# A change to a kernel

A Trainium2 kernel in raw Bass. Each change is traced through the code before it is run; then its result is given, and at the end why.

## The inputs

From the reference program:

~~~python
kernel_name = 'mk_seq_preln_d1_jaxref_r4_3d0f44'
_drawn_inputs = setup_inputs
def setup_inputs(seed: int=0):
    np.random.seed(seed)
    _w = jnp.asarray
    def _L0_attn_setup():
        import jax, jax.numpy as jnp
        import numpy as np
        HIDDEN = 1024
        NUM_HEADS = 32
        HEAD_DIM = HIDDEN // NUM_HEADS
        def _fp8_roundtrip(x):
            return x.astype(jnp.float8_e4m3fn).astype(jnp.float32)
        key = jax.random.key(seed)
        ks = jax.random.split(key, 10)
        B, S = (2, 1024)
        hidden_states = jax.random.normal(ks[0], (B, S, HIDDEN), dtype=jnp.float32)
        scale = 0.02
        def lin(kw, kb):
            w = jax.random.normal(kw, (HIDDEN, HIDDEN), dtype=jnp.float32) * scale
            b = jax.random.normal(kb, (HIDDEN,), dtype=jnp.float32) * scale
            return (w, b)
        wq, bq = lin(ks[1], ks[2])
        wk, bk = lin(ks[3], ks[4])
        wv, bv = lin(ks[5], ks[6])
        wl, bl = lin(ks[7], ks[8])
        wq, bq = (_fp8_roundtrip(wq), _fp8_roundtrip(bq))
        wk, bk = (_fp8_roundtrip(wk), _fp8_roundtrip(bk))
        wv, bv = (_fp8_roundtrip(wv), _fp8_roundtrip(bv))
        return {'hidden_states': hidden_states, 'wq': wq, 'bq': bq, 'wk': wk, 'bk': bk, 'wv': wv, 'bv': bv, 'wl': wl, 'bl': bl}
    _L0_attn_in = _L0_attn_setup()
    def _L0_ffn_setup():
        import jax, jax.numpy as jnp
        import numpy as np
        B, S, D_IN, D_OUT = (2, 512, 1024, 1024)
        E, K, R = (8, 2, 16)
        SCALING = 32.0 / 16.0
        key = jax.random.key(seed)
        ks = jax.random.split(key, 6)
        x = jax.random.normal(ks[0], (B, S, D_IN), dtype=jnp.float32)
        gate_w = jax.random.normal(ks[1], (E, D_IN), dtype=jnp.float32) * 0.02
        base_w = jax.random.normal(ks[2], (D_OUT, D_IN), dtype=jnp.float32) * 0.02
        base_b = jax.random.normal(ks[3], (D_OUT,), dtype=jnp.float32) * 0.02
        lora_A = jax.random.normal(ks[4], (E, R, D_IN), dtype=jnp.float32) * 0.02
        lora_B = jax.random.normal(ks[5], (E, D_OUT, R), dtype=jnp.float32) * 0.02
        return {'x': x, 'gate_w': gate_w, 'base_w': base_w, 'base_b': base_b, 'lora_A': lora_A, 'lora_B': lora_B}
    _L0_ffn_in = _L0_ffn_setup()
    _d = {'L0_attn_hidden_states': _L0_attn_in['hidden_states'], 'L0_attn_wq': _L0_attn_in['wq'], 'L0_attn_bq': _L0_attn_in['bq'], 'L0_attn_wk': _L0_attn_in['wk'], 'L0_attn_bk': _L0_attn_in['bk'], 'L0_attn_wv': _L0_attn_in['wv'], 'L0_attn_bv': _L0_attn_in['bv'], 'L0_attn_wl': _L0_attn_in['wl'], 'L0_attn_bl': _L0_attn_in['bl'], 'L0_ffn_gate_w': _L0_ffn_in['gate_w'], 'L0_ffn_base_w': _L0_ffn_in['base_w'], 'L0_ffn_base_b': _L0_ffn_in['base_b'], 'L0_ffn_lora_A': _L0_ffn_in['lora_A'], 'L0_ffn_lora_B': _L0_ffn_in['lora_B']}
    _x0 = _d['L0_attn_hidden_states']
    _d['L0_attn_hidden_states'] = jax.random.normal(jax.random.fold_in(jax.random.key(seed), 1), (2, 2048, 1024), dtype=_x0.dtype)
    del _x0
    return _d
def setup_inputs(seed=0):
    import zlib
    import numpy as np
    out = dict(_drawn_inputs(seed))
    spreads = {}
    factors = {'L0_attn_bq': 31.796, 'L0_attn_bk': 25.72, 'L0_attn_bv': 8.0, 'L0_ffn_base_b': 3.589}
    for name, (base, spread) in spreads.items():
        noise = np.random.default_rng([zlib.crc32(name.encode()), seed]).standard_normal(out[name].shape)
        drawn = base * np.exp(spread * noise) if base else spread * noise
        out[name] = jnp.asarray(drawn.astype(out[name].dtype))
    for name, factor in factors.items():
        out[name] = (out[name] * factor).astype(out[name].dtype)
    return out
~~~

## The kernel

This version passes the check below. Parts that the changes do not touch are left out, as marked.

~~~python
from contextlib import ExitStack
import concourse.bass as bass
from concourse import mybir
P = 128
QD = 32
NQ = P // QD
HID = 1024
HEADS = 32
HD = HID // HEADS
assert HD == QD and HEADS == QD
KC = HID // P
HALF = 512
NB = HID // HALF
EXPERTS = 8
RANK = 16
ER = EXPERTS * RANK
AG = ER + EXPERTS
LORA_SCALING = 32.0 / 16.0
LN_EPS = 1e-5
X_SCALE_EXP = 8
W_SCALE_EXP = 14
A_SCALE_EXP = 14
SCORE_SCALE = 1.0 / float(HD) ** 0.5
ALU = mybir.AluOpType
ACT = mybir.ActivationFunctionType
AX = mybir.AxisListType
F32 = mybir.dt.float32
F16 = mybir.dt.float16
I32 = mybir.dt.int32
U32 = mybir.dt.uint32
RMAX = bass.bass_isa.ReduceOp.max
GROUPS = ("k", "q", "v", "base")
MATRICES = ("ag", "q", "k", "v", "base")
AG_, A_, B_, V_, BASE_ = range(len(MATRICES))
def block_kernel(nc, x, wT, agT, lora_b, biases, out):
    T = x.shape[0] // P
    with ExitStack() as ctx:
        def sb(name, shape, dt=F32):
            return ctx.enter_context(nc.sbuf_tensor(name, shape, dt))
        def ps(name, shape, dt=F32):
            return ctx.enter_context(nc.psum_tensor(name, shape, dt))
        def sem(name):
            return ctx.enter_context(nc.semaphore(name))
        w_hi = {g: sb(f"w_hi_{g}", [P, KC, HID], F16) for g in ("k", "q")}
        w_lo = {g: sb(f"w_lo_{g}", [P, KC, HID], F16) for g in ("k", "q")}
        v_parts = sb("v_parts", [P, 2, KC, HID], F16)
        base_parts = sb("base_parts", [P, KC, 2, HID], F16)
        w_hi["v"], w_lo["v"] = v_parts[:, 0, :, :], v_parts[:, 1, :, :]
        w_hi["base"], w_lo["base"] = base_parts[:, :, 0, :], base_parts[:, :, 1, :]
# ... lines 50 to 81 left out
        NG = len(MATRICES)
# ... lines 83 to 99 left out
        acc_to_a = sb("acc_to_a", [P, 3])
        block_diag_len = QD * P
        work = sb("work", [P, block_diag_len + 10 * HID])
        at = [0]
        def carve(n):
            at[0] += n
            return work[:, at[0] - n:at[0]]
        stage = work[:, 0:KC * HID].rearrange("p (k n) -> p k n", k=KC)
        diag = carve(block_diag_len).bitcast(F16).rearrange("p (t a c) -> p t a c", t=QD, a=2)
        soft = carve(HID)
        res = carve(HID)
        x1 = carve(HID)
        y = carve(HID)
        assert at[0] == KC * HID
        ld = carve(HID)
        xn = carve(HID)
        ev = carve(HID)
        moving_parts = carve(HID).bitcast(F16).rearrange("p (t a c) -> p t a c", t=QD, a=2)
        turned = carve(HID)
        spread_parts = carve(HID).bitcast(F16).rearrange("p (t a c) -> p t a c", t=QD, a=2)
        ag_stage = work[:, at[0] - 3 * HID:at[0] - 3 * HID + KC * AG].rearrange("p (k n) -> p k n", k=KC)
        assert KC * AG <= 2 * HID
        q_stage = v_parts[:, :, :, :].rearrange("p a k n -> p (a k n)").bitcast(F32).rearrange(
            "p (k n) -> p k n", k=KC)
        base_slots = base_parts[:, :, :, :].rearrange("p k a n -> p (k a n)").bitcast(F32).rearrange(
            "p (k n) -> p k n", k=KC)
        HK = KC // 2
        SHIFT = 3
        staged = {MATRICES[A_]: [stage[:, k, :] for k in range(KC)],
                  "ag": [ag_stage[:, k, :] for k in range(KC)],
                  MATRICES[B_]: [q_stage[:, k, :] for k in range(KC)],
                  "v": [stage[:, k, :] for k in range(KC)],
                  "base": [base_slots[:, SHIFT + k, :] if k < KC - SHIFT else stage[:, k, :] for k in range(KC)]}
        order = {g: [*range(KC)] if g in ("ag", "base") else [*range(HK, KC), *range(HK)] for g in MATRICES}
        lo_flag_int = sb("lo_flag_int", [P, 1], I32)
        x_hi = sb("x_hi", [P, KC, P], F16)
# ... lines 136 to 138 left out
        row_hi = sb("row_hi", [P, HID], F16)
# ... lines 140 to 155 left out
        attn_ps = ps("attn_ps", [P, HID])
# ... lines 157 to 178 left out
        diag_zero = sem("diag_zero")
# ... lines 180 to 188 left out
        row_summed = sem("row_summed")
# ... lines 190 to 196 left out
        row1_lo = sem("row1_lo")
        xhi_ready = sem("xhi_ready")
        xlo_ready = sem("xlo_ready")
# ... lines 200 to 208 left out
        a_hi_ready = sem("a_hi_ready")
        b_hi_ready = sem("b_hi_ready")
        v_hi_ready = sem("v_hi_ready")
        p_hi_ready = sem("p_hi_ready")
        a_lo_ready = sem("a_lo_ready")
# ... lines 214 to 216 left out
        adiag_ready = sem("adiag_ready")
        vdiag_ready = sem("vdiag_ready")
# ... lines 219 to 226 left out
        ctx_acc = sem("ctx_acc")
        ctx_turned = sem("ctx_turned")
# ... lines 229 to 235 left out
        row2_lo = sem("row2_lo")
        x2hi_ready = sem("x2hi_ready")
# ... lines 238 to 251 left out
        lowt_ready = sem("lowt_ready")
        base_acc = sem("base_acc")
        base_free = sem("base_free")
        block = ctx.enter_context(nc.Block())
        FIRST, SECOND = MATRICES[A_], MATRICES[B_]
        turned3 = turned.rearrange("p (t c) -> p t c", t=QD)
        A_ACT, A_DVE = (0, 1), (2, 3)
        V_ACT, V_DVE = (0, 1, 2), (3,)
        def spread_quadrant(copy, g, ready):
            s = slice(g * QD, (g + 1) * QD)
            copy(diag[s, :, :, s], spread_parts[s, :, :, :]).then_inc(ready, 1)
        A_STEPS = 9
        act_hi = {"ag": 6, "k": 6, "q": 6, "v": KC, "base": KC}
        act_before = {g: sum(act_hi[m] for m in MATRICES[:j]) for j, g in enumerate(MATRICES)}
        n_split = NG * KC
        def rows(ap, t):
            return ap[bass.ds(t * P, P), :]
        def pipeline(eng, step, tail):
            step(0, prev=False, nxt=True)
            with eng.Fori(1, T - 1) as t:
                step(t, prev=True, nxt=True)
            step(T - 1, prev=True, nxt=False)
            tail(T)
        @block.sync
        def _(sp):
            sp.dma_start(ld, rows(x, 0)).then_inc(ld_loaded, 16)
            def turn1_hi(t):
                sp.wait_ge(row1_hi, t + 1)
                sp.dma_start_transpose(x_hi[:, :, :], row_hi[:, :]).then_inc(xhi_ready, 16)
            def turn1_lo(t):
                sp.wait_ge(row1_lo, t + 1)
                sp.dma_start_transpose(x_lo[:, :, :], row_lo[:, :]).then_inc(xlo_ready, 16)
            def turn2_hi(p):
                sp.wait_ge(row2_hi, p + 1)
                sp.dma_start_transpose(x2_hi[:, :, :], row_hi[:, :]).then_inc(x2hi_ready, 16)
            def turn2_lo(p):
                sp.wait_ge(row2_lo, p + 1)
                sp.dma_start_transpose(x2_lo[:, :, :], row_lo[:, :]).then_inc(x2lo_ready, 16)
            def load(g):
                src = wT[GROUPS.index(g)]
                for k in order[g]:
                    if g == "v":
                        sp.wait_ge(w_lo_done, A_ * KC + order[FIRST].index(k) + 1)
                    elif g == "base" and k >= KC - SHIFT:
                        sp.wait_ge(w_lo_done, V_ * KC + order["v"].index(k) + 1)
                    sp.dma_start(staged[g][k], src[k * P:(k + 1) * P, :]).then_inc(w_loaded[g][k], 16)
            sp.dma_start(ag_stage, agT.rearrange("(k p) n -> p k n", p=P)).then_inc(ag_loaded, 16)
            load(FIRST)
            turn1_hi(0)
            turn1_lo(0)
            load(SECOND)
            for g in MATRICES[1:]:
                b = GROUPS.index(g)
                sp.dma_start(bias[g][:, :], biases[b:b + 1, :].to_broadcast([P, HID])).then_inc(const_loaded, 16)
            sp.dma_start(lora_up[:, :], lora_b).then_inc(const_loaded, 16)
            sp.wait_ge(xn_ready0, 1)
            sp.dma_start(ld, rows(x, 1)).then_inc(ld_loaded, 16)
            load("v")
            load("base")
            def step(t, prev, nxt):
                if prev:
                    sp.wait_ge(x1_ready, t)
                    sp.dma_start(res, rows(x, t)).then_inc(res_loaded, 16)
                    turn2_hi(t - 1)
                if prev:
                    turn2_lo(t - 1)
                if t + 2 < T:
                    sp.wait_ge(centred, t + 1)
                    sp.dma_start(ld, rows(x, t + 2)).then_inc(ld_loaded, 16)
                if nxt:
                    sp.wait_ge(v_acc, 2 * t + 2)
                    turn1_hi(t + 1)
                    turn1_lo(t + 1)
                if prev:
                    sp.wait_ge(base_free, 2 * t + 2)
                    sp.dma_start(rows(out, t - 1), y).then_inc(y_stored, 16)
                else:
                    sp.wait_ge(w_lo_done, n_split)
                    sp.dma_start(res, rows(x, 0)).then_inc(res_loaded, 16)
            step(0, prev=False, nxt=True)
            for t in range(1, T - 1):
# ... lines 333 to 335 left out
            turn2_lo(T - 1)
            sp.wait_ge(base_free, 2 * T + 2)
            sp.dma_start(rows(out, T - 1), y).then_inc(y_stored, 16)
            sp.wait_ge(y_stored, 16 * (T + 1))
        @block.gpsimd
        def _(pool):
            nc.gpsimd.memset(ident[:, :], 0.0).then_inc(ident_zero, 1)
            pool.wait_ge(ident_zero, 1)
            nc.gpsimd.affine_select(out=ident[:, :], in_=ident[:, :], compare_op=ALU.not_equal, fill=1.0, base=0,
                                    pattern=[[-1, P]], channel_multiplier=1).then_inc(consts_set, 1)
            for e in range(EXPERTS):
                nc.gpsimd.memset(expert_no[:, e:e + 1], float(e)).then_inc(consts_set, 1)
            nc.gpsimd.memset(eps_sum[:, :], HID * LN_EPS).then_inc(consts_set, 1)
            nc.gpsimd.memset(pow_half[:, :], -0.5).then_inc(consts_set, 1)
            nc.gpsimd.memset(x_scale[:, :], 2.0 ** X_SCALE_EXP * float(HID) ** 0.5).then_inc(consts_set, 1)
            pool.wait_ge(consts_set, EXPERTS + 4)
            def row_root(t):
                pool.wait_ge(squared, t)
                nc.gpsimd.tensor_tensor(var1[:, :], square_sum[:, :], eps_sum[:, :], ALU.add).then_inc(var_ready1, 1)
                pool.wait_ge(var_ready1, t)
                nc.gpsimd.tensor_tensor(root1[:, :], var1[:, :], pow_half[:, :], ALU.pow).then_inc(root_ready1, 1)
                pool.wait_ge(root_ready1, t)
                nc.gpsimd.tensor_tensor(rstd1[:, :], root1[:, :], x_scale[:, :], ALU.mult).then_inc(rstd_ready1, 1)
            def root(t, var_done, rstd_done):
                pool.wait_ge(var_done, t + 1)
                nc.gpsimd.tensor_tensor(rstd2[:, :], var2[:, :], pow_half[:, :], ALU.pow).then_inc(rstd_done, 1)
            def second_lo(t):
                pool.wait_ge(b_hi_ready, t + 1)
                nc.gpsimd.tensor_tensor(moving_parts[:, :, 1, :], turned3, moving_parts[:, :, 0, :],
                                        ALU.subtract).then_inc(b_lo_ready, 1)
            def v_low(t):
                pool.wait_ge(v_hi_ready, t + 1)
                nc.gpsimd.tensor_tensor(spread_parts[:, :, 1, :], turned3, spread_parts[:, :, 0, :],
                                        ALU.subtract).then_inc(v_lo_ready, 1)
            def base_bias(p):
                pool.wait_ge(xn2_ready, p + 1)
                nc.gpsimd.tensor_tensor(x1, x1, bias["base"][:, :], ALU.add).then_inc(x1_biased, 1)
            def matrix_max(j):
                pool.wait_ge(max_part, j + 1)
                nc.gpsimd.partition_all_reduce(w_max[:, j:j + 1], w_part_max[:, j:j + 1], P, RMAX).then_inc(max_all, 1)
            root(0, var_ready0, rstd_ready0)
            for j in range(BASE_):
                matrix_max(j)
            pool.drain()
            pool.wait_ge(w_lo_done, BASE_ * KC)
            nc.gpsimd.memset(work[:, 0:block_diag_len], 0.0).then_inc(diag_zero, 1)
            pool.wait_ge(const_loaded, 16 * (len(GROUPS) + 1))
            def step(t, prev, nxt):
                if prev:
                    root(t - 1, var_ready2, rstd_ready2)
                if nxt:
                    row_root(t + 1)
                second_lo(t)
                v_low(t)
                if prev:
                    base_bias(t - 1)
                else:
                    pool.wait_ge(lo_flagged, 1)
                    nc.gpsimd.partition_all_reduce(lo_flag_all[:, :], lo_flag[:, :], P, RMAX).then_inc(lo_reduced, 1)
                    matrix_max(BASE_)
            def tail(t):
                root(t - 1, var_ready2, rstd_ready2)
                base_bias(t - 1)
            pipeline(pool, step, tail)
        @block.scalar
        def _(act):
            magnitudes = [part[:, :, :].rearrange("p k n -> p (k n)") for part in (x2_hi, x2_lo)]
            def sums(g):
                j = MATRICES.index(g)
                for i, k in enumerate(order[g]):
                    if g == "ag":
                        act.wait_ge(ag_loaded, 16)
                    else:
                        act.wait_ge(w_loaded[g][k], 16)
                    n = j * KC + i
                    if n >= 2:
                        act.wait_ge(sum_chunk, n - 1)
                    nc.scalar.activation(magnitudes[n % 2][:, 0:staged[g][k].shape[-1]], staged[g][k], ACT.Abs,
                                         accum_out=w_chunk_sum[:, j, k:k + 1]).then_inc(sum_chunk, 1)
            def high_parts(g, hi):
                j = MATRICES.index(g)
                act.wait_ge(scale_ready, j + 1)
                for k in order[g][:act_hi[g]]:
                    if g == "base" and k >= SHIFT:
                        act.wait_ge(w_lo_done, BASE_ * KC + k - SHIFT + 1)
                    nc.scalar.activation(hi[:, k, :], staged[g][k], ACT.Copy,
                                         scale=w_scale[:, j:j + 1]).then_inc(w_hi_act, 1)
            act.wait_ge(xn_ready0, 1)
            nc.scalar.copy(row_hi[:, :], xn).then_inc(row1_hi, 1)
            sums("ag")
            sums(FIRST)
# ... lines 427 to 430 left out
            sums("v")
            act.wait_ge(const_loaded, 16 * (len(GROUPS) + 1))
            for i in range(3):
                nc.scalar.activation(ev, biases_sb[:, i, :], ACT.Abs,
# ... lines 435 to 441 left out
            def row2_high(p, turned_before):
                act.wait_ge(xn2_ready, p + 1)
                act.wait_ge(xhi_ready, turned_before)
                nc.scalar.copy(row_hi[:, :], xn).then_inc(row2_hi, 1)
            def centre(t, prev):
                act.wait_ge(ld_loaded, 16 * (t + 1))
                if prev:
                    act.wait_ge(x2hi_ready, 16 * (t - 1))
                else:
                    act.wait_ge(xhi_ready, 16)
                nc.scalar.activation(row_hi[:, :], ld, ACT.Copy, accum_out=row_sum[:, :]).then_inc(row_summed, 1)
                act.wait_ge(row_summed, t)
                nc.scalar.mul(neg_mean[:, :], row_sum[:, :], -1.0 / HID).then_inc(mean_ready, 1)
                act.wait_ge(mean_ready, t)
                if prev:
                    act.wait_ge(row2_lo, t - 1)
                else:
                    act.wait_ge(row1_lo, 1)
                nc.scalar.activation(xn, ld, ACT.Identity, bias=neg_mean[:, 0:1]).then_inc(centred, 1)
                act.wait_ge(centred, t)
                nc.scalar.activation(row_hi[:, :], xn, ACT.Square, accum_out=square_sum[:, :]).then_inc(squared, 1)
            def row1_high(t):
                act.wait_ge(rstd_ready1, t)
                nc.scalar.activation(row_hi[:, :], xn, ACT.Copy, scale=rstd1[:, 0:1]).then_inc(row1_hi, 1)
            def gate_exp(p):
                act.wait_ge(gap_ready, p + 1)
                nc.scalar.activation(e2[:, :], gap[:, :], ACT.Exp).then_inc(e2_ready, 1)
            def low_copy(p):
                act.wait_ge(low_turned, p + 1)
                nc.scalar.copy(low[:, :], low_ps[:, 2 * P:3 * P]).then_inc(lowt_ready, 1)
            def step(t, prev, nxt):
                if prev:
                    row2_high(t - 1, 16 * (t + 1))
                act.wait_ge(at_ready, t + 1)
                if prev:
                    act.wait_ge(vdiag_ready, NQ * t)
                nc.scalar.copy(spread_parts[:, :, 0, :], turned3).then_inc(a_hi_ready, 1)
                if not prev:
                    act.wait_ge(diag_zero, 1)
                else:
                    act.wait_ge(ctx_acc, t)
                act.wait_ge(a_lo_ready, t + 1)
                for g in A_ACT:
                    spread_quadrant(nc.scalar.copy, g, adiag_ready)
                if nxt:
                    centre(t + 1, prev)
                act.wait_ge(bt_ready, t + 1)
                nc.scalar.copy(moving_parts[:, :, 0, :], turned3).then_inc(b_hi_ready, 1)
                if nxt:
                    row1_high(t + 1)
                if not prev:
                    sums("base")
                act.wait_ge(vt_ready, t + 1)
                act.wait_ge(adiag_ready, NQ * (t + 1))
                nc.scalar.copy(spread_parts[:, :, 0, :], turned3).then_inc(v_hi_ready, 1)
                if prev:
                    gate_exp(t - 1)
                act.wait_ge(shifted, t + 1)
                nc.scalar.activation(soft, soft, ACT.Exp, scale=score_undo[:, 0:1]).then_inc(exped, 1)
                act.wait_ge(v_lo_ready, t + 1)
                act.wait_ge(scored, t + 1)
                spread_quadrant(nc.scalar.copy, V_ACT[0], vdiag_ready)
                if prev:
                    low_copy(t - 1)
                act.wait_ge(pt_ready, t + 1)
                nc.scalar.copy(moving_parts[:, :, 0, :], turned3).then_inc(p_hi_ready, 1)
                for g in V_ACT[1:]:
                    spread_quadrant(nc.scalar.copy, g, vdiag_ready)
                if not prev:
                    high_parts("base", w_hi["base"])
            def tail(t):
                row2_high(t - 1, 16 * t)
                gate_exp(t - 1)
                low_copy(t - 1)
            pipeline(act, step, tail)
        @block.vector
        def _(dve):
# ... lines 519 to 555 left out
            def lora_scaling():
                nc.vector.tensor_tensor(lora_scale0[:, :], w_undo[:, AG_:AG_ + 1], w_scale[:, BASE_:BASE_ + 1],
                                        ALU.mult).then_inc(lora_scaled, 1)
                dve.wait_ge(lora_scaled, 1)
                nc.vector.tensor_scalar(lora_scale[:, :], lora_scale0[:, :], 2.0 ** X_SCALE_EXP * LORA_SCALING,
                                        None, ALU.mult).then_inc(lora_scaled, 1)
                dve.wait_ge(lora_scaled, 2)
            def flag_low_parts():
                dve.wait_ge(lo_squared, 1)
                nc.vector.tensor_reduce(lo_top[:, :], low_ps[:, 0:P], AX.X, ALU.max,
                                        apply_absolute_value=True).then_inc(lo_step, 1)
                dve.wait_ge(lo_step, 1)
                nc.vector.tensor_scalar(lo_flag[:, :], lo_top[:, :], 0.0, None, ALU.not_equal).then_inc(lo_flagged, 1)
            def publish_flag():
                dve.wait_ge(lo_reduced, 1)
                nc.vector.tensor_copy(lo_flag_int[:, :], lo_flag_all[:, :]).then_inc(flag_ready, 1)
            def ln_stats(t, i, src, mean_done, var_done):
                for h in range(2):
                    nc.vector.bn_stats(stats[:, i, h, :], src[:, h * HALF:(h + 1) * HALF])
                dve.drain()
                nc.vector.bn_aggr(mv[:, i, :], stats[:, i, :, :].rearrange("p a b -> p (a b)")).then_inc(mean_done, 1)
                dve.wait_ge(mean_done, t + 1)
                nc.vector.tensor_scalar(var2[:, :], mv[:, i, 1:2], 2.0 ** (-2 * X_SCALE_EXP),
                                        LN_EPS * 2.0 ** (-2 * X_SCALE_EXP), ALU.mult, ALU.add).then_inc(var_done, 1)
            def normalise(t, i, src, rstd_done, ready):
                dve.wait_ge(rstd_done, t + 1)
                nc.vector.tensor_scalar(xn, src, mv[:, i, 0:1], rstd2[:, 0:1], ALU.subtract, ALU.mult).then_inc(ready, 1)
            a_steps = [0]
            def a_next(instruction):
                instruction.then_inc(a_step, 1)
                a_steps[0] += 1
                dve.wait_ge(a_step, a_steps[0])
# ... lines 588 to 604 left out
            def add_bias(t, n, g, bank, acc_done, biased):
                dve.wait_ge(acc_done, 2 * t + n + 1)
                i = MATRICES.index(g) - A_
                s = slice(n * HALF, (n + 1) * HALF)
                nc.vector.scalar_tensor_tensor(out=ev[:, s], in0=acc[bank][:, :], scalar=acc_to_a[:, i:i + 1],
                                               in1=bias[g][:, s], op0=ALU.mult, op1=ALU.add).then_inc(biased, 1)
# ... lines 611 to 614 left out
            dve.wait_ge(row1_hi, 1)
            nc.vector.tensor_tensor(row_lo[:, :], xn, row_hi[:, :], ALU.subtract).then_inc(row1_lo, 1)
            scale("ag")
            scale(FIRST)
# ... lines 619 to 623 left out
            attention_scales()
            dve.wait_ge(const_loaded, 16 * (len(GROUPS) + 1))
            dve.wait_ge(consts_set, EXPERTS + 4)
            def gate_top(p):
                dve.wait_ge(ag_acc, p + 1)
                nc.vector.tensor_scalar(logits[:, :], low_ps[:, ER:AG], w_undo[:, AG_:AG_ + 1], None,
                                        ALU.mult)
                dve.drain()
                nc.vector.max(best[:, :], logits[:, :]).then_inc(best_ready, 1)
                dve.wait_ge(best_ready, p + 1)
                nc.vector.tensor_tensor(gap[:, :], best[:, 1:2], best[:, 0:1], ALU.subtract).then_inc(gap_ready, 1)
# ... lines 635 to 658 left out
            def finish(p, n):
                s = slice(n * HALF, (n + 1) * HALF)
                if n == 0:
                    dve.wait_ge(x1_biased, p + 1)
                    dve.wait_ge(y_stored, 16 * (p + 1))
                dve.wait_ge(base_acc, 2 * p + n + 1)
                nc.vector.scalar_tensor_tensor(out=y[:, s], in0=dense_acc[n][:, :], scalar=w_undo[:, BASE_:BASE_ + 1],
                                               in1=x1[:, s], op0=ALU.mult, op1=ALU.add).then_inc(base_free, 1)
            def attention_end(p):
                dve.wait_ge(ctx_acc, p + 1)
                dve.wait_ge(p_lo_ready, p + 1)
                nc.vector.transpose(turned.rearrange("p (h d) -> p h d", h=HEADS),
                                    attn_ps[:, :].rearrange("p (t h) -> p h t", t=QD)).then_inc(ctx_turned, 1)
                dve.wait_ge(ctx_turned, p + 1)
                dve.wait_ge(res_loaded, 16 * (p + 1))
                dve.wait_ge(base_free, 2 * p + 2)
                nc.vector.scalar_tensor_tensor(out=x1, in0=turned, scalar=ctx_undo[:, 0:1], in1=res, op0=ALU.mult,
                                               op1=ALU.add).then_inc(x1_ready, 1)
                dve.wait_ge(x1_ready, p + 1)
                ln_stats(p, 1, x1, mean_ready2, var_ready2)
            def norm2(p, rows_before):
                dve.wait_ge(row1_lo, rows_before)
                normalise(p, 1, x1, rstd_ready2, xn2_ready)
            def row2_low(p):
                dve.wait_ge(row2_hi, p + 1)
                dve.wait_ge(xlo_ready, 16 * (p + 2))
                nc.vector.tensor_tensor(row_lo[:, :], xn, row_hi[:, :], ALU.subtract).then_inc(row2_lo, 1)
            def row1_low(t, prev):
                dve.wait_ge(row1_hi, t + 1)
                if prev:
                    dve.wait_ge(x2lo_ready, 16 * (t - 1))
                else:
                    dve.wait_ge(xlo_ready, 16)
                nc.vector.scalar_tensor_tensor(out=row_lo[:, :], in0=xn, scalar=rstd1[:, 0:1], in1=row_hi[:, :],
                                               op0=ALU.mult, op1=ALU.subtract).then_inc(row1_lo, 1)
            def turn_first(t):
                dve.wait_ge(a_biased, 2 * t + 2)
                nc.vector.transpose(turned.rearrange("p (t h) -> p h t", t=QD), ev_heads).then_inc(at_ready, 1)
            def first_low(t):
                dve.wait_ge(a_hi_ready, t + 1)
                nc.vector.tensor_tensor(spread_parts[:, :, 1, :], turned3, spread_parts[:, :, 0, :],
                                        ALU.subtract).then_inc(a_lo_ready, 1)
            def step(t, prev, nxt):
                if prev:
                    dve.wait_ge(vt_ready, t)
                    add_bias(t, 0, FIRST, 0, a_acc, a_biased)
                    attention_end(t - 1)
# ... lines 706 to 710 left out
                    row2_low(t - 1)
                    first_low(t)
                else:
                    first_low(t)
                    dve.wait_ge(at_ready, 1)
                    add_bias(t, 0, SECOND, 2, b_acc, b_biased)
                if not prev:
                    dve.wait_ge(diag_zero, 1)
                dve.wait_ge(a_lo_ready, t + 1)
                for g in A_DVE:
                    spread_quadrant(nc.vector.tensor_copy, g, adiag_ready)
                add_bias(t, 1, SECOND, 0, b_acc, b_biased)
                dve.wait_ge(b_biased, 2 * t + 2)
                dve.wait_ge(a_lo_ready, t + 1)
                nc.vector.transpose(turned.rearrange("p (t h) -> p h t", t=QD), ev_heads).then_inc(bt_ready, 1)
                dve.wait_ge(bt_ready, t + 1)
                add_bias(t, 0, "v", 1, v_acc, v_biased)
# ... lines 728 to 731 left out
                dve.wait_ge(b_lo_ready, t + 1)
                nc.vector.transpose(turned.rearrange("p (t d) -> p d t", t=QD),
                                    ev.rearrange("p (h d) -> p d h", h=HEADS)).then_inc(vt_ready, 1)
                if prev:
                    gate_top(t - 1)
# ... lines 737 to 751 left out
                dve.wait_ge(inv_ready, t + 1)
                if not prev:
                    publish_flag()
                nc.vector.scalar_tensor_tensor(out=s3, in0=s3, scalar=2.0 ** A_SCALE_EXP,
                                               in1=inv[:, :].unsqueeze(2).to_broadcast([P, QD, QD]), op0=ALU.mult,
                                               op1=ALU.mult).then_inc(prob_ready, 1)
                dve.wait_ge(prob_ready, t + 1)
                dve.wait_ge(v_lo_ready, t + 1)
                nc.vector.transpose(turned, soft).then_inc(pt_ready, 1)
                for g in V_DVE:
                    spread_quadrant(nc.vector.tensor_copy, g, vdiag_ready)
                dve.wait_ge(p_hi_ready, t + 1)
                nc.vector.tensor_tensor(moving_parts[:, :, 1, :], turned3, moving_parts[:, :, 0, :],
                                        ALU.subtract).then_inc(p_lo_ready, 1)
                if prev:
                    finish(t - 1, 0)
                    finish(t - 1, 1)
                else:
                    scale("base")
                    split("base", w_hi["base"], w_lo["base"])
                    dve.wait_ge(undo_ready, NG)
                    lora_scaling()
            def tail(t):
                attention_end(t - 1)
                norm2(t - 1, t)
                dve.wait_ge(row2_hi, t)
                nc.vector.tensor_tensor(row_lo[:, :], xn, row_hi[:, :], ALU.subtract).then_inc(row2_lo, 1)
                gate_top(t - 1)
                gate_rest(t - 1)
                finish(t - 1, 0)
                finish(t - 1, 1)
# ... lines 783 to 789 left out
        def _(pe):
            pe.wait_ge(consts_set, EXPERTS + 4)
            def project(g, n, bank, done, any_low):
                cols = slice(n * HALF, (n + 1) * HALF)
# ... lines 794 to 803 left out
                for k in range(KC):
                    mm = nc.tensor.matmul(dst, x_lo[:, k, :], w_hi[g][:, k, cols], start=False, stop=(k == KC - 1))
                mm.then_inc(done, 1)
            def square_low_parts(g):
                for k in range(KC):
                    for c in range(HID // P):
                        part = w_lo[g][:, k, c * P:(c + 1) * P]
                        mm = nc.tensor.matmul(low_ps[:, 0:P], part, part, start=(g == FIRST and k == 0 and c == 0),
                                              stop=(g == "v" and k == KC - 1 and c == HID // P - 1))
                if g == "v":
                    mm.then_inc(lo_squared, 1)
            terms = ((0, 0), (0, 1), (1, 0))
            def attend(done):
                for i in range(QD):
                    for n, (spread_part, moving_part) in enumerate(terms):
                        mm = nc.tensor.matmul(attn_ps[:, i * QD:(i + 1) * QD], diag[:, i, spread_part, :],
                                              moving_parts[:, i, moving_part, :], start=(n == 0),
                                              stop=(n == len(terms) - 1))
                mm.then_inc(done, 1)
            def experts(p):
                pe.wait_ge(x2hi_ready, 16 * (p + 1))
                pe.wait_ge(x2lo_ready, 16 * (p + 1))
                pe.wait_ge(lowt_ready, p + 1)
                dst = low_ps[:, 0:AG]
                for k in range(KC):
                    nc.tensor.matmul(dst, x2_hi[:, k, :], ag_hi[:, k, :], start=(k == 0), stop=False)
                    nc.tensor.matmul(dst, x2_hi[:, k, :], ag_lo[:, k, :], start=False, stop=False)
                    mm = nc.tensor.matmul(dst, x2_lo[:, k, :], ag_hi[:, k, :], start=False, stop=(k == KC - 1))
                mm.then_inc(ag_acc, 1)
            def turn_low(p):
                pe.wait_ge(low_ready, p + 1)
                nc.tensor.transpose(low_ps[:, 2 * P:3 * P], low[:, :], ident[:, :]).then_inc(low_turned, 1)
            parts_of = ((x2_hi, w_hi["base"]), (x2_hi, w_lo["base"]), (x2_lo, w_hi["base"]))
            def dense(n, first, last):
                cols = slice(n * HALF, (n + 1) * HALF)
                for k in range(first, last):
                    for m, (rows_part, w_part) in enumerate(parts_of):
                        nc.tensor.matmul(dense_acc[n][:, :], rows_part[:, k, :], w_part[:, k, cols],
                                         start=(k == 0 and m == 0), stop=False)
            def dense_lora(p):
                pe.wait_ge(lowt_ready, p + 2)
                for n in range(NB):
                    nc.tensor.matmul(dense_acc[n][:, :], low[:, :], lora_up[:, n * HALF:(n + 1) * HALF],
                                     start=False, stop=True).then_inc(base_acc, 1)
            def dense_all(p):
                pe.wait_ge(base_free, 2 * p + 1)
                dense(0, 0, KC)
                pe.wait_ge(base_free, 2 * p + 2)
                dense(1, 0, KC // 2)
                turn_low(p)
                dense(1, KC // 2, KC)
                dense_lora(p)
            def context(p):
                pe.wait_ge(vdiag_ready, NQ * (p + 1))
                pe.wait_ge(p_lo_ready, p + 1)
                attend(ctx_acc)
            any_low = [None]
            def step(t, prev, nxt):
                pe.wait_ge(xhi_ready, 16 * (t + 1))
                pe.wait_ge(xlo_ready, 16 * (t + 1))
                if prev:
                    pe.wait_ge(b_biased, 2 * t)
                else:
                    pe.wait_ge(w_lo_done, (A_ + 1) * KC)
                project(FIRST, 0, 0, a_acc, any_low[0])
                if prev:
                    context(t - 1)
                    pe.wait_ge(v_biased, 2 * t - 1)
                project(FIRST, 1, 1, a_acc, any_low[0])
                if prev:
                    pe.wait_ge(v_biased, 2 * t)
                else:
                    pe.wait_ge(w_lo_done, (B_ + 1) * KC)
                project(SECOND, 0, 2, b_acc, any_low[0])
                pe.wait_ge(a_biased, 2 * t + 1)
                project(SECOND, 1, 0, b_acc, any_low[0])
                if not prev:
                    square_low_parts(FIRST)
                    square_low_parts(SECOND)
                    pe.wait_ge(w_lo_done, (V_ + 1) * KC)
                pe.wait_ge(a_biased, 2 * t + 2)
                project("v", 0, 1, v_acc, any_low[0])
                pe.wait_ge(b_biased, 2 * t + 1)
                project("v", 1, 2, v_acc, any_low[0])
                if prev:
                    experts(t - 1)
                    pe.wait_ge(ctx_turned, t)
                pe.wait_ge(adiag_ready, NQ * (t + 1))
                pe.wait_ge(b_lo_ready, t + 1)
                attend(scored)
                if prev:
                    pe.wait_ge(w_lo_done, n_split)
                    dense_all(t - 1)
                else:
                    square_low_parts("v")
                    pe.wait_ge(flag_ready, 1)
                    any_low[0] = pe.value_load(lo_flag_int[0:1, 0:1], min_val=0, max_val=1)
            def tail(t):
                context(t - 1)
                experts(t - 1)
                dense_all(t - 1)
            pipeline(pe, step, tail)
def kernel(**inputs):
# ... lines 907 to 909 left out
    def get(name):
        return np.asarray(inputs[name])
    x = get("L0_attn_hidden_states")
    B, S, D = x.shape
# ... lines 914 to 923 left out
    args = [nc.dram_tensor(n, a.shape, mybir.dt.from_np(a.dtype), kind="ExternalInput").ap()
            for n, a in arrays.items()]
    out = nc.dram_tensor("out_dram", (B * S, D), F32, kind="ExternalOutput").ap()
# ... lines 927 to 930 left out
~~~

## The check

Each version is built for the chip and then run in the instruction-level simulator with its race detector on. The run must end, and the outputs must be finite and agree with the reference within bounds. A version can fail by a data race, a semaphore race, a deadlock, NaN or inf, wrong values, a read of memory that it has not written, or a refusal by the build. The simulator fills memory that was never written with NaN and refuses most reads of bytes that still belong to an earlier tile.

## Change 1, to the kernel above

~~~diff
--- before.py
+++ after.py
@@ -30,7 +30,7 @@
 U32 = mybir.dt.uint32
 RMAX = bass.bass_isa.ReduceOp.max
 GROUPS = ("k", "q", "v", "base")
-MATRICES = ("ag", "q", "k", "v", "base")
+MATRICES = ("ag", "k", "q", "v", "base")
 AG_, A_, B_, V_, BASE_ = range(len(MATRICES))
 def block_kernel(nc, x, wT, agT, lora_b, biases, out):
     T = x.shape[0] // P
@@ -105,7 +105,7 @@
             at[0] += n
             return work[:, at[0] - n:at[0]]
         stage = work[:, 0:KC * HID].rearrange("p (k n) -> p k n", k=KC)
-        diag = carve(block_diag_len).bitcast(F16).rearrange("p (t a c) -> p t a c", t=QD, a=2)
+        diag = carve(block_diag_len).bitcast(F16).rearrange("p (a g t c) -> p a g t c", a=2, g=NQ, t=QD)
         soft = carve(HID)
         res = carve(HID)
         x1 = carve(HID)
@@ -114,9 +114,10 @@
         ld = carve(HID)
         xn = carve(HID)
         ev = carve(HID)
-        moving_parts = carve(HID).bitcast(F16).rearrange("p (t a c) -> p t a c", t=QD, a=2)
+        dense_parts = carve(HID).bitcast(F16).rearrange("p (t a c) -> p t a c", t=QD, a=2)
         turned = carve(HID)
-        spread_parts = carve(HID).bitcast(F16).rearrange("p (t a c) -> p t a c", t=QD, a=2)
+        k_parts = carve(HID).bitcast(F16).rearrange("p (a t c) -> p a t c", t=QD, a=2)
+        v_parts_t = k_parts.rearrange("p a t c -> p (a t c)").rearrange("p (t a c) -> p t a c", t=QD, a=2)
         ag_stage = work[:, at[0] - 3 * HID:at[0] - 3 * HID + KC * AG].rearrange("p (k n) -> p k n", k=KC)
         assert KC * AG <= 2 * HID
         q_stage = v_parts[:, :, :, :].rearrange("p a k n -> p (a k n)").bitcast(F32).rearrange(
@@ -255,11 +256,11 @@
         block = ctx.enter_context(nc.Block())
         FIRST, SECOND = MATRICES[A_], MATRICES[B_]
         turned3 = turned.rearrange("p (t c) -> p t c", t=QD)
-        A_ACT, A_DVE = (0, 1), (2, 3)
-        V_ACT, V_DVE = (0, 1, 2), (3,)
-        def spread_quadrant(copy, g, ready):
-            s = slice(g * QD, (g + 1) * QD)
-            copy(diag[s, :, :, s], spread_parts[s, :, :, :]).then_inc(ready, 1)
+        C_ACT_FIRST, C_ACT_LAST, C_DVE = (0, 1), (2,), (3,)
+        def spread_v(copy, c):
+            for j in range(NQ):
+                src = v_parts_t[j * QD:(j + 1) * QD, c::NQ, :, :].rearrange("p t a c -> p a t c")
+                copy(diag[c * QD:(c + 1) * QD, :, c, j::NQ, :], src).then_inc(vdiag_ready, 1)
         A_STEPS = 9
         act_hi = {"ag": 6, "k": 6, "q": 6, "v": KC, "base": KC}
         act_before = {g: sum(act_hi[m] for m in MATRICES[:j]) for j, g in enumerate(MATRICES)}
@@ -308,13 +309,29 @@
             sp.dma_start(ld, rows(x, 1)).then_inc(ld_loaded, 16)
             load("v")
             load("base")
+            def spread_k(a, t):
+                for j in range(NQ):
+                    s = slice(j * QD, (j + 1) * QD)
+                    sp.dma_start(diag[s, a, j, :, :], k_parts[s, a, :, :]).then_inc(adiag_ready, 16)
+            def first_hi(t):
+                sp.wait_ge(a_hi_ready, t + 1)
+                if t > 0:
+                    sp.wait_ge(ctx_acc, t)
+                else:
+                    sp.wait_ge(diag_zero, 1)
+                spread_k(0, t)
+            def first_lo(t):
+                sp.wait_ge(a_lo_ready, t + 1)
+                spread_k(1, t)
             def step(t, prev, nxt):
                 if prev:
                     sp.wait_ge(x1_ready, t)
                     sp.dma_start(res, rows(x, t)).then_inc(res_loaded, 16)
                     turn2_hi(t - 1)
+                first_hi(t)
                 if prev:
                     turn2_lo(t - 1)
+                first_lo(t)
                 if t + 2 < T:
                     sp.wait_ge(centred, t + 1)
                     sp.dma_start(ld, rows(x, t + 2)).then_inc(ld_loaded, 16)
@@ -361,11 +378,11 @@
                 nc.gpsimd.tensor_tensor(rstd2[:, :], var2[:, :], pow_half[:, :], ALU.pow).then_inc(rstd_done, 1)
             def second_lo(t):
                 pool.wait_ge(b_hi_ready, t + 1)
-                nc.gpsimd.tensor_tensor(moving_parts[:, :, 1, :], turned3, moving_parts[:, :, 0, :],
+                nc.gpsimd.tensor_tensor(dense_parts[:, :, 1, :], turned3, dense_parts[:, :, 0, :],
                                         ALU.subtract).then_inc(b_lo_ready, 1)
             def v_low(t):
                 pool.wait_ge(v_hi_ready, t + 1)
-                nc.gpsimd.tensor_tensor(spread_parts[:, :, 1, :], turned3, spread_parts[:, :, 0, :],
+                nc.gpsimd.tensor_tensor(v_parts_t[:, :, 1, :], turned3, v_parts_t[:, :, 0, :],
                                         ALU.subtract).then_inc(v_lo_ready, 1)
             def base_bias(p):
                 pool.wait_ge(xn2_ready, p + 1)
@@ -474,39 +491,35 @@
                     row2_high(t - 1, 16 * (t + 1))
                 act.wait_ge(at_ready, t + 1)
                 if prev:
-                    act.wait_ge(vdiag_ready, NQ * t)
-                nc.scalar.copy(spread_parts[:, :, 0, :], turned3).then_inc(a_hi_ready, 1)
-                if not prev:
-                    act.wait_ge(diag_zero, 1)
-                else:
-                    act.wait_ge(ctx_acc, t)
-                act.wait_ge(a_lo_ready, t + 1)
-                for g in A_ACT:
-                    spread_quadrant(nc.scalar.copy, g, adiag_ready)
+                    act.wait_ge(vdiag_ready, 4 * NQ * t)
+                nc.scalar.copy(k_parts[:, 0, :, :], turned3).then_inc(a_hi_ready, 1)
                 if nxt:
                     centre(t + 1, prev)
                 act.wait_ge(bt_ready, t + 1)
-                nc.scalar.copy(moving_parts[:, :, 0, :], turned3).then_inc(b_hi_ready, 1)
+                if prev:
+                    act.wait_ge(ctx_acc, t)
+                nc.scalar.copy(dense_parts[:, :, 0, :], turned3).then_inc(b_hi_ready, 1)
                 if nxt:
                     row1_high(t + 1)
                 if not prev:
                     sums("base")
                 act.wait_ge(vt_ready, t + 1)
-                act.wait_ge(adiag_ready, NQ * (t + 1))
-                nc.scalar.copy(spread_parts[:, :, 0, :], turned3).then_inc(v_hi_ready, 1)
+                act.wait_ge(adiag_ready, 2 * 16 * NQ * (t + 1))
+                nc.scalar.copy(v_parts_t[:, :, 0, :], turned3).then_inc(v_hi_ready, 1)
                 if prev:
                     gate_exp(t - 1)
                 act.wait_ge(shifted, t + 1)
                 nc.scalar.activation(soft, soft, ACT.Exp, scale=score_undo[:, 0:1]).then_inc(exped, 1)
                 act.wait_ge(v_lo_ready, t + 1)
                 act.wait_ge(scored, t + 1)
-                spread_quadrant(nc.scalar.copy, V_ACT[0], vdiag_ready)
+                for c in C_ACT_FIRST:
+                    spread_v(nc.scalar.copy, c)
                 if prev:
                     low_copy(t - 1)
                 act.wait_ge(pt_ready, t + 1)
-                nc.scalar.copy(moving_parts[:, :, 0, :], turned3).then_inc(p_hi_ready, 1)
-                for g in V_ACT[1:]:
-                    spread_quadrant(nc.scalar.copy, g, vdiag_ready)
+                nc.scalar.copy(dense_parts[:, :, 0, :], turned3).then_inc(p_hi_ready, 1)
+                for c in C_ACT_LAST:
+                    spread_v(nc.scalar.copy, c)
                 if not prev:
                     high_parts("base", w_hi["base"])
             def tail(t):
@@ -667,8 +680,8 @@
             def attention_end(p):
                 dve.wait_ge(ctx_acc, p + 1)
                 dve.wait_ge(p_lo_ready, p + 1)
-                nc.vector.transpose(turned.rearrange("p (h d) -> p h d", h=HEADS),
-                                    attn_ps[:, :].rearrange("p (t h) -> p h t", t=QD)).then_inc(ctx_turned, 1)
+                nc.vector.transpose(turned.rearrange("p (h d) -> p d h", h=HEADS),
+                                    attn_ps[:, :].rearrange("p (t d) -> p d t", t=QD)).then_inc(ctx_turned, 1)
                 dve.wait_ge(ctx_turned, p + 1)
                 dve.wait_ge(res_loaded, 16 * (p + 1))
                 dve.wait_ge(base_free, 2 * p + 2)
@@ -696,7 +709,7 @@
                 nc.vector.transpose(turned.rearrange("p (t h) -> p h t", t=QD), ev_heads).then_inc(at_ready, 1)
             def first_low(t):
                 dve.wait_ge(a_hi_ready, t + 1)
-                nc.vector.tensor_tensor(spread_parts[:, :, 1, :], turned3, spread_parts[:, :, 0, :],
+                nc.vector.tensor_tensor(k_parts[:, 1, :, :], turned3, k_parts[:, 0, :, :],
                                         ALU.subtract).then_inc(a_lo_ready, 1)
             def step(t, prev, nxt):
                 if prev:
@@ -714,11 +727,6 @@
                     first_low(t)
                     dve.wait_ge(at_ready, 1)
                     add_bias(t, 0, SECOND, 2, b_acc, b_biased)
-                if not prev:
-                    dve.wait_ge(diag_zero, 1)
-                dve.wait_ge(a_lo_ready, t + 1)
-                for g in A_DVE:
-                    spread_quadrant(nc.vector.tensor_copy, g, adiag_ready)
                 add_bias(t, 1, SECOND, 0, b_acc, b_biased)
                 dve.wait_ge(b_biased, 2 * t + 2)
                 dve.wait_ge(a_lo_ready, t + 1)
@@ -758,10 +766,10 @@
                 dve.wait_ge(prob_ready, t + 1)
                 dve.wait_ge(v_lo_ready, t + 1)
                 nc.vector.transpose(turned, soft).then_inc(pt_ready, 1)
-                for g in V_DVE:
-                    spread_quadrant(nc.vector.tensor_copy, g, vdiag_ready)
+                for c in C_DVE:
+                    spread_v(nc.vector.tensor_copy, c)
                 dve.wait_ge(p_hi_ready, t + 1)
-                nc.vector.tensor_tensor(moving_parts[:, :, 1, :], turned3, moving_parts[:, :, 0, :],
+                nc.vector.tensor_tensor(dense_parts[:, :, 1, :], turned3, dense_parts[:, :, 0, :],
                                         ALU.subtract).then_inc(p_lo_ready, 1)
                 if prev:
                     finish(t - 1, 0)
@@ -814,11 +822,13 @@
                     mm.then_inc(lo_squared, 1)
             terms = ((0, 0), (0, 1), (1, 0))
             def attend(done):
-                for i in range(QD):
-                    for n, (spread_part, moving_part) in enumerate(terms):
-                        mm = nc.tensor.matmul(attn_ps[:, i * QD:(i + 1) * QD], diag[:, i, spread_part, :],
-                                              moving_parts[:, i, moving_part, :], start=(n == 0),
-                                              stop=(n == len(terms) - 1))
+                for i4 in range(QD // NQ):
+                    for n, (dense_part, spread_part) in enumerate(terms):
+                        for c in range(NQ):
+                            i = i4 * NQ + c
+                            mm = nc.tensor.matmul(attn_ps[c * QD:(c + 1) * QD, i4 * P:(i4 + 1) * P],
+                                                  dense_parts[:, i, dense_part, :], diag[:, spread_part, :, i, :],
+                                                  start=(n == 0), stop=(n == len(terms) - 1))
                 mm.then_inc(done, 1)
             def experts(p):
                 pe.wait_ge(x2hi_ready, 16 * (p + 1))
@@ -854,7 +864,7 @@
                 dense(1, KC // 2, KC)
                 dense_lora(p)
             def context(p):
-                pe.wait_ge(vdiag_ready, NQ * (p + 1))
+                pe.wait_ge(vdiag_ready, 4 * NQ * (p + 1))
                 pe.wait_ge(p_lo_ready, p + 1)
                 attend(ctx_acc)
             any_low = [None]
@@ -888,7 +898,7 @@
                 if prev:
                     experts(t - 1)
                     pe.wait_ge(ctx_turned, t)
-                pe.wait_ge(adiag_ready, NQ * (t + 1))
+                pe.wait_ge(adiag_ready, 2 * 16 * NQ * (t + 1))
                 pe.wait_ge(b_lo_ready, t + 1)
                 attend(scored)
                 if prev:
~~~

### Trace

1. The diff in order, reading only.
 - `MATRICES` becomes ag, k, q, v, base, so `FIRST` is "k" and `SECOND` is "q".
 - `diag` is viewed as `p a g t c`, that is 2·4·32·32 f16.
 - `moving_parts` becomes `dense_parts`. `spread_parts` becomes `k_parts` (a t c), with `v_parts_t` (t a c) over the same bytes.
 - `spread_quadrant` becomes `spread_v`, 4 copies per `c`.
 - SP gains `spread_k`, `first_hi` and `first_lo`. `adiag_ready` now rises by 16 per DMA.
 - Pool: operand names only.
 - ACT loses its K spread with the waits on `diag_zero`, `ctx_acc` and `a_lo_ready`. It gains a `ctx_acc` wait before the `b_hi` copy and new counts on `vdiag_ready` and `adiag_ready`.
 - DVE: `attention_end` views change, the K spread with two waits goes, and the V spread is c = 3.
 - PE: `attend` has dense data stationary, diag moving, and 32-partition outputs. Two waits are rescaled.

2. Sizes. `diag` holds 2·4·32·32 = 8192 f16 = 4096 fp32 words, equal to `block_diag_len` = 32·128. `k_parts` holds 2·32·32 = 2048 f16 = 1024 words. The carve order is unchanged, so all offsets stand.

3. Do the scores still mean q·k with query heads on partitions? The first transpose gives `turned[(j,d), (t,h)]` for token 32j+t, provided `ev_heads` (left out) is the head view. K is spread by `diag[s, a, j, :, :]` from `k_parts[s, a, :, :]`, both [32, 32, 32]. The block is nonzero only where g = j. For i = 4·i4+c, stationary `dense_parts[:, i, dense_part, :]` is [128, 32] and moving `diag[:, spread_part, :, i, :]` is [128, 4, 32]. Output row 32c+hq, column 128·i4+32g+hk, is token 32g+4·i4+c. With i = 5: i4 = 1, c = 1, rows 32..63, columns 128..255. Keys are contiguous in 32s, so a softmax over the last 32 is over keys. That is why k had to become `FIRST`.

4. Does V meet the permuted probabilities? `nc.vector.transpose(turned, soft)` gives `[(c,hk), (s,hq)]` with s = 4·i4+g. The matching v row is token 32g+4·i4+c, held in `v_parts_t[(g,hk), 4·i4+c, a, d]`. `spread_v` reads `v_parts_t[j*QD:(j+1)*QD, c::NQ, :, :]` permuted to [32, 2, 8, 32] and writes `diag[c*QD:(c+1)*QD, :, c, j::NQ, :]`, also [32, 2, 8, 32]. For j = 2, c = 1, m = 3: source t = 13, token 77; destination s = 14, whose token is 64+12+1 = 77. These agree.

5. Context output: i = s = 4·i4+g puts rows at 32g and columns at 128·i4+32c+d. So `attn_ps[(g,hq), (t,d)]` with t = 4·i4+c. `attention_end` reads `p (t d) -> p d t`: each block d is [hq, t], turned to [t, hq], and written to `p (h d) -> p d h`. Token and feature land where the residual expects them.

6. Does an old value survive in `diag`? K fills every (a, t, c) of block g = j. V fills, for each c, j = 0..3 with stride 4, so all 32 slots. Both write only the same diagonal blocks; the rest stays at the memset zero.

7. PSUM accumulation: is a `start` able to clear a neighbour's partial sum? In quadrant c the order is i4 = 0: n = 0, 1, 2, then i4 = 1. Other c values lie in other quadrants. The Trainium skill's "PSUM — Partial Sum Buffer" page clears per bank × written quadrant, so the four interleaved groups are independent. Columns 128·i4..128·i4+127 never cross 512. All matmuls use K = 128, hence one row tile, and the output start c·32 is a legal column tile.

8. `adiag_ready`: 4 DMAs for hi and 4 for lo, 16 each, 128 per step. The waits are 128 at t = 0, 2176 at t = 16 and 4096 at t = 31 (T = 4096/128 = 32). Could a partial set satisfy one? Each is the full sum, and the next step's DMAs wait `a_hi_ready` t+2, which ACT gives only after its own wait for 128(t+1). They also wait `ctx_acc` t+1, after PE's wait. No foreign increment can help.

9. `vdiag_ready`: ACT issues (2+1)·4 and DVE 4, so 16 per step; waits are 16t and 16(p+1). Increments of step t+1 need `scored` t+2, which needs the new K, which follows ACT's wait for 16(t+1). DVE's own wait for the score is in lines left out; its probabilities cannot precede `exped`, and `shifted` must derive from the scores.

10. Byte reuse of `k_parts`/`v_parts_t`. The v hi copy writes interleaved slots covering both k halves. It follows `act.wait_ge(adiag_ready, 2 * 16 * NQ * (t + 1))`, so all eight DMA reads have landed. DVE's lo read preceded `a_lo_ready`, which SP waited for. Next step, k hi follows `vdiag_ready` 16t, and k lo follows `a_hi_ready`. Pool's `v_low` finished before ACT's spread.

11. `diag` reuse. The K DMA of step t follows `ctx_acc` t, or `diag_zero` at t = 0. The lo DMAs are later on SP, behind the same waits. V copies follow `scored`, after PE read K. Ordered both ways.

12. Waits removed from ACT: `ctx_acc` also protected `dense_parts` from the b_hi copy; the new `act.wait_ge(ctx_acc, t)` just before it restores that. `centre(t+1)` writes `row_hi`, `xn` and `row_sum`, guarded by `x2hi_ready` and `row2_lo`, or `xhi_ready` and `row1_lo` at the start. None relied on the spread.

13. Waits removed from DVE: could `add_bias(t, 1, SECOND, ...)` overwrite `ev` while `turn_first` reads it? `first_low` waited `a_hi_ready` t+1, which ACT raised after `at_ready` t+1, so that read is over. The wait on `a_lo_ready` still stands before the next write of `turned`. `soft` lies in the old stage area, but its first write needs `scored`, hence `adiag_ready`, hence `diag_zero`.

14. Deadlock through SP? At t = 0 it waits `a_hi_ready` 1 and `diag_zero`; neither needs a later SP DMA, since v and base loads are already issued. At t = 1: `turn2_hi(0)` needs `row2_hi`, then `first_hi(1)` needs `a_hi_ready` 2 and `ctx_acc` 1, then `turn2_lo(0)` needs `row2_lo` 1, then `a_lo_ready` 2. DVE runs `row2_low` then `first_low`, the same order. `row2_low` needs `xlo_ready` 32, issued in step 0. ACT reaches `a_hi` without `turn2_lo`. `v_acc` needs no `adiag_ready`. At t = 31 no `centre` or `turn1` remains, and the spreads are still inside `step`.

15. Legality. The V copies move 32 partitions from start 32j to 32c, one SBUF input each. The DMA operands keep partitions in dim 0. Whether the builder accepts a 2-D output against a 3-D moving operand is not stated by the Trainium skill; element counts match at 128.

16. The swap in left-out lines: `attention_scales`, `scale`, `split` and the construction of `bias` are not printed. The printed uses go by name or by `MATRICES.index`, `act_hi` is 6 for both, and the score scale is a product of the two. No printed line breaks.

17. Weighing: no fault found. The riskiest new access is the V hi copy over bytes the SP DMAs read, closed by ACT's wait for 128(t+1). What remains is a hard-coded order in unseen scaling lines or a builder shape check. The forecast is that the version passes.

Verdict before the run: it passes the check (chance of passing: 80 in 100).

### Result

The version failed with a data race.

~~~text
RaceCondition: Single-core race (core 0)
WRITE(row_hi) without proper synchronization with prior op READ(row_hi) which is DVE instruction #128, but this WRITE is only synchronized with DVE instructions through #126.
Prior Instruction I-1624 : DVE TensorTensor wait:S[xlo_ready]>=R[DVE_tmp_1621] out=[dt.float16@row_lo_set:[[1024, 128], [1, 1024]]] in=[dt.float32@work_set+9216:[[14336, 128], [1, 1024]], dt.float16@row_hi_set:[[1024, 128], [1, 1024]]] op=AluOpType.subtract  update:S[row2_lo]++1
Current Instruction I-1251 : ACT Activation wait:S[x2hi_ready]>=R[Activation_tmp_1241] out=[dt.float16@row_hi_set:[[1024, 128], [1, 1024]], dt.float32@columns_set+11:[[24, 128], [1, 1]]] in=[dt.float32@work_set+8192:[[14336, 128], [1, 1024]], 0, 1, 0] func=ActivationFunctionType.Copy  update:S[row_summed]++1
~~~

## Trying a fix

DVE instruction I-1624, the subtract in `row2_low` that raises `row2_lo`, reads `row_hi`; the ACT instruction I-1251, the first activation of `centre`, overwrites it. ACT is known to follow DVE only through #126, and the read is #128. In step t, `at_ready` precedes `row2_low(t - 1)` on DVE, and `x2hi_ready` covers only SP's transpose read. The removed `act.wait_ge(a_lo_ready, t + 1)` covered the read, because `first_low(t)` follows `row2_low(t - 1)`. Step 12 counted `row2_lo` as a guard, but `centre` waits for it only before writing `xn`. A repair must order the first `row_hi` write after `row2_lo`. Moving that wait up needs no new count and leaves the K spread on SP. The `row1_lo` branch has the same late placement, though `at_ready` 1 already covers it; both move together.

~~~diff
--- before.py
+++ after.py
@@ -465,14 +465,12 @@
                 if prev:
                     act.wait_ge(x2hi_ready, 16 * (t - 1))
+                    act.wait_ge(row2_lo, t - 1)
                 else:
                     act.wait_ge(xhi_ready, 16)
+                    act.wait_ge(row1_lo, 1)
                 nc.scalar.activation(row_hi[:, :], ld, ACT.Copy, accum_out=row_sum[:, :]).then_inc(row_summed, 1)
                 act.wait_ge(row_summed, t)
                 nc.scalar.mul(neg_mean[:, :], row_sum[:, :], -1.0 / HID).then_inc(mean_ready, 1)
                 act.wait_ge(mean_ready, t)
-                if prev:
-                    act.wait_ge(row2_lo, t - 1)
-                else:
-                    act.wait_ge(row1_lo, 1)
                 nc.scalar.activation(xn, ld, ACT.Identity, bias=neg_mean[:, 0:1]).then_inc(centred, 1)
                 act.wait_ge(centred, t)
~~~

For `centre(t + 1)`, `row2_lo` reaches t only after the DVE read finishes, so the `row_hi` write is ordered. The wait still precedes the `xn` write. It adds no cycle: `row2_low(t - 1)` needs `row2_hi` from earlier in the same ACT step and `xlo_ready` 16(t + 1) from SP's previous step. The counts are unchanged. The remaining risk is a second race hidden by the first, or wrong values from the matrix order in left-out scaling lines; a pass is more likely. Chance of passing: 85 in 100.

The patched version passed the check.

The run confirms that the order is complete for the check and the values agree; the patched version was not run on a chip. The patch cures the fault: the first `row_hi` write now follows the DVE read. It gives up the overlap of the row sum and the mean with that subtract, and keeps all of change 1. The moved `row1_lo` wait was not tested alone. That `at_ready` comes before `row2_low(t - 1)` rests on a call of `turn_first` in left-out lines, though the message agrees.

## Why change 1 failed

The deciding rule comes from the Trainium skill's page "Trainium Architecture — The Big Picture": the engines run in parallel and synchronize only through semaphores, so the wait must stand before the overwrite. Until change 1, the `a_lo_ready` wait ahead of ACT's K copies did that for `centre`. On a chip ACT could overwrite `row_hi` during the subtract and spoil `row_lo`; how often was not run.

The trace in hindsight. Step 12 went wrong where it says "None relied on the spread". It treated three buffers and two waits as one set, without placing each wait against each write. The order in `centre` was `x2hi_ready`, write `row_hi`, `mean_ready`, then `row2_lo`, write `xn`. Listing the readers of the `row_hi` value that `row2_high` wrote gives SP's `turn2_hi` and DVE's `row2_low`, and only the first is covered at the write.

Step 12 also gives `row1_lo` as a guard of the first trip, where it again came after the `row_hi` write. Step 1 had listed the removed `a_lo_ready` wait, but no step followed what else it ordered. Step 17's "no fault found" rests on step 12 and is false with it. The counts 128, 2176 and 4096 in step 8 recount correctly.

To carry over. When a block is moved to another engine and its waits go with it, take each later write on the old engine and name, for every reader of that buffer, a wait or an explicit drain standing before that write that covers the read, directly or through a chain of other waits. A wait further down the same function does not count.
